# A change to a kernel

A Trainium2 kernel in Tile for eight cores. Each change is traced through the code before it is run; then its result is given, and at the end why.

## The kernel

This version passes the check below.

~~~python
import ml_dtypes
import numpy as np
import concourse.bass as bass
import concourse.tile as tile
from concourse import mybir
from concourse.kernels.custom_comms.mesh import tile_mesh_allgather_device
BF = mybir.dt.bfloat16
F32 = mybir.dt.float32
ALU = mybir.AluOpType
AF = mybir.ActivationFunctionType
AX = mybir.AxisListType
def input_shard_spec():
    return {"L0_attn_tokens": (("core_a", "core_b", "hbm"), None, None)}
def _consts():
    c = np.zeros((128, 674), np.float32)
    f = np.zeros((128, 146), np.float32)
    c[:, :128] = np.eye(128)
    for p in range(128):
        hh = p // 16
        par, s = hh % 2, hh // 2
        for m in range(2):
            c[p, 128 + 16 * m + 8 * par + 4 * m + s] = 1.0
        c[p, 160 + p // 64] = 1.0
        f[p, par] = 1.0
    for g in range(4):
        for h in range(4):
            f[:, 2 + 4 * g + h] = 1.0 if h < g else 0.0
    f[:, 18:146] = 1.0
    f[:, 18:146:16] = 0.0
    for i in range(4):
        for p in range(128):
            c[2 * i + p // 64, 162 + 128 * i + p] = 1.0
    return c.astype(ml_dtypes.bfloat16), f
def kernel(tc, ins, outs):
    nc = tc.nc
    x = ins["L0_attn_tokens"]
    Wqg = ins["L0_attn_Wqg"]
    Wkv = ins["L0_attn_Wkv"]
    Wout = ins["L0_attn_Wout"]
    out = outs[0]
    V, S, P, T = nc.vector, nc.scalar, nc.gpsimd, nc.tensor
    NB, TB, NT = 2, 4, 8
    NE = 18
    cc_, ff_ = _consts()
    ctab = nc.inline_tensor(cc_, name="ctab")
    ftab = nc.inline_tensor(ff_, name="ftab")
    fT_dram = nc.dram_tensor("fT_dram", [NB, 2, 8, 512], BF)
    cT_dram = nc.dram_tensor("cT_dram", [16, 1024], BF)
    import contextlib
    with contextlib.ExitStack() as ctx:
        def pool(name, bufs, **k):
            return ctx.enter_context(tc.tile_pool(name=name, bufs=bufs, **k))
        cp = pool("const", 1)
        wp = pool("w", 1)
        pp = pool("work", 2)
        ps_sim = pool("pssim", 2, space=bass.MemoryType.PSUM)
        ps_gu = pool("psgu", 2, space=bass.MemoryType.PSUM)
        ps_ag = pool("psag", 1, space=bass.MemoryType.PSUM)
        ps_ac = pool("psac", 1, space=bass.MemoryType.PSUM)
        def small(shape, dtype, name):
            return ps_ag.tile(shape, dtype, name=name, tag="ag")
        x_sb = cp.tile([128, NT, 256], BF, name="x_sb")
        xv = x.rearrange("b (t p) c -> p (b t) c", p=128)
        cst = cp.tile([128, 674], BF, name="cst")
        fst = cp.tile([128, 146], F32, name="fst")
        wqg = pp.tile([128, 2, 16, 80], BF, name="wqg", tag="vs")
        wkv = pp.tile([128, 2, 16, 80], BF, name="wkv", tag="evk", bufs=1)
        bias_bc = cp.tile([128, 16], BF, name="bias_bc")
        nc.sync.dma_start(out=x_sb[:, 0:2, :], in_=xv[:, 0:2, :])
        nc.scalar.dma_start(out=x_sb[:, 2:4, :], in_=xv[:, 2:4, :])
        nc.sync.dma_start(out=cst[:], in_=ctab[:, :])
        nc.sync.dma_start(out=fst[:], in_=ftab[:, :])
        nc.gpsimd.dma_start(out=wkv[:], in_=Wkv.rearrange("(k p) (h d) -> p k h d", p=128, d=80))
        nc.gpsimd.dma_start(out=wqg[:], in_=Wqg.rearrange("(k p) (h d) -> p k h d", p=128, d=80))
        nc.sync.dma_start(out=x_sb[:, 4:8, :], in_=xv[:, 4:8, :])
        nc.sync.dma_start(out=bias_bc[:], in_=ins["L0_ffn_e_bias"][:].partition_broadcast(128))
        rwT = cp.tile([128, 2, 16], BF, name="rwT")
        nc.sync.dma_start_transpose(rwT[:], ins["L0_ffn_router_weight"][:, :])
        xraw = pp.tile([128, 2, 1024], BF, name="xraw", tag="fbc", bufs=1)
        nc.sync.dma_start_transpose(xraw[:], x.rearrange("b n c -> (b n) c"))
        gT = wp.tile([128, 2, NE * 128], BF, name="gT")
        uT = wp.tile([128, 2, NE * 128], BF, name="uT")
        dT = wp.tile([128, NE, 256], BF, name="dT")
        gw = ins["L0_ffn_gate_w"].rearrange("e i h -> (e i) h")
        uw = ins["L0_ffn_up_w"].rearrange("e i h -> (e i) h")
        dw = ins["L0_ffn_down_w"].rearrange("e h i -> (e h) i")
        nc.sync.dma_start_transpose(gT[:, :, 2048:2304], ins["L0_ffn_sh_gate_w"][:, :])
        nc.sync.dma_start_transpose(uT[:, :, 2048:2304], ins["L0_ffn_sh_up_w"][:, :])
        nc.sync.dma_start_transpose(gT[:, :, 0:2048], gw)
        nc.sync.dma_start_transpose(uT[:, :, 0:2048], uw)
        nc.sync.dma_start_transpose(dT[:, 0:16, :].rearrange("p e h -> p (e h)"), dw)
        nc.sync.dma_start_transpose(dT[:, 16:18, :], ins["L0_ffn_sh_down_w"][:, :])
        wo = wp.tile([128, 8, 256], BF, name="wo")
        wov = Wout.rearrange("(i c par d) n -> c par d i n", c=2, par=2, d=64)
        for c in range(2):
            for par in range(2):
                nc.sync.dma_start(out=wo[64 * c:64 * c + 64, 4 * par:4 * par + 4, :], in_=wov[c, par])
        warm = cp.tile([128, 1], F32, name="warm")
        V.memset(warm[:], 0.0)
        S.activation(warm[:], warm[:], AF.Silu)
        ident = cst[:, 0:128]
        sel = cst[:, 128:162]
        ones = cp.tile([128, 128], BF, name="ones")
        V.memset(ones[:], 1.0)
        e8 = cst[0:8, 162:674].rearrange("p (i c) -> p i c", c=128)
        mask = [fst[:, 0:1], fst[:, 1:2]]
        tri = fst[:, 2:18]
        scan0 = fst[:, 18:146]
        wq = cp.tile([128, 2, 256], BF, name="wq")
        wk = cp.tile([128, 2, 256], BF, name="wk")
        wg = wp.tile([128, 2, 2, 512], BF, name="wg")
        for k in range(2):
            P.tensor_copy(wq[:, k, :].rearrange("p (h d) -> p h d", d=16), wqg[:, k, :, 0:16])
            P.tensor_copy(wk[:, k, :].rearrange("p (h d) -> p h d", d=16), wkv[:, k, :, 0:16])
            for par in range(2):
                P.tensor_copy(wg[:, k, par, :].rearrange("p (h d) -> p h d", d=64), wqg[:, k, par::2, 16:80])
        I32 = mybir.dt.int32
        def rsqrt(y, xin, n):
            t = pp.tile([128, n], F32, name="nt%d" % n)
            V.tensor_scalar(t[:].bitcast(I32), xin.bitcast(I32), 1, None, ALU.arith_shift_right)
            V.tensor_scalar(y.bitcast(I32), t[:].bitcast(I32), -1.0, 1597463007.0, ALU.mult, ALU.add)
            for _ in range(2):
                V.tensor_tensor(t[:], y, y, ALU.mult)
                V.scalar_tensor_tensor(t[:], t[:], -0.5, xin, ALU.mult, ALU.mult)
                V.scalar_tensor_tensor(y, t[:], 1.5, y, ALU.add, ALU.mult)
        mv = cp.tile([128, NT, 2], F32, name="mv")
        rstd = cp.tile([128, NT], F32, name="rstd")
        vare = cp.tile([128, NT], F32, name="vare")
        xnT = cp.tile([128, 2, 1024], BF, name="xnT")
        def ln(b):
            ts4 = slice(4 * b, 4 * b + 4)
            for t in range(4 * b, 4 * b + 4):
                st = pp.tile([128, 6], F32, name="st")
                V.bn_stats(st[:], x_sb[:, t, :])
                V.bn_aggr(mv[:, t, :], st[:])
            V.tensor_scalar(vare[:, ts4], mv[:, ts4, 1], 1e-5, None, ALU.add)
            rsqrt(rstd[:, ts4], vare[:, ts4], 4)
            for t in range(4 * b, 4 * b + 4):
                xn = pp.tile([128, 256], BF, name="xn")
                V.tensor_scalar(xn[:], x_sb[:, t, :], mv[:, t, 0:1], rstd[:, t:t + 1], ALU.subtract, ALU.mult)
                pt = ps_gu.tile([128, 2, 128], BF, name="pt", tag="gu")
                for k in range(2):
                    T.transpose(pt[:, k, :], xn[:, k * 128:(k + 1) * 128], ident)
                S.copy(xnT[:, :, t * 128:(t + 1) * 128], pt[:])
        def router():
            lg = small([128, NT + 1, 16], F32, "lg")
            for t in range(NT):
                for k in range(2):
                    T.matmul(lg[:, t, :], xraw[:, k, t * 128:(t + 1) * 128], rwT[:, k, :], start=(k == 0), stop=(k == 1))
            for k in range(2):
                T.matmul(lg[:, NT, :], ones[:], rwT[:, k, :], start=(k == 0), stop=(k == 1))
            n = [0]
            def r3(a, b_=16):
                n[0] += 1
                return cp.tile([128, NT, a, b_] if b_ != 16 else [128, NT, a], F32, name="rt%d" % n[0])
            lgs = cp.tile([128, NT + 1, 16], F32, name="lgs")
            V.tensor_copy(lgs[:], lg[:])
            a0 = r3(16)
            V.tensor_tensor(a0[:], mv[:, :, 0:1].broadcast_to([128, NT, 16]), lgs[:, NT:NT + 1, :].broadcast_to([128, NT, 16]), ALU.mult)
            V.tensor_tensor(a0[:], lgs[:, 0:NT, :], a0[:], ALU.subtract)
            V.tensor_tensor(a0[:], a0[:], rstd[:].unsqueeze(2).broadcast_to([128, NT, 16]), ALU.mult)
            th = r3(16)
            S.activation(th[:], a0[:], AF.Tanh, scale=0.5)
            sc = r3(16)
            V.tensor_scalar(sc[:], th[:], 0.5, 0.5, ALU.mult, ALU.add)
            sb_ = r3(16)
            V.tensor_tensor(sb_[:], sc[:], bias_bc[:].unsqueeze(1).broadcast_to([128, NT, 16]), ALU.add)
            s4 = sb_[:].rearrange("p t (g e) -> p t g e", e=4)
            mx, mn = r3(4, 2), r3(4, 2)
            V.tensor_tensor(mx[:], s4[:, :, :, 0:2], s4[:, :, :, 2:4], ALU.max)
            V.tensor_tensor(mn[:], s4[:, :, :, 0:2], s4[:, :, :, 2:4], ALU.min)
            t1, t2, t3 = r3(4, 1), r3(4, 1), r3(4, 1)
            V.tensor_tensor(t1[:], mx[:, :, :, 0:1], mx[:, :, :, 1:2], ALU.max)
            V.tensor_tensor(t2[:], mx[:, :, :, 0:1], mx[:, :, :, 1:2], ALU.min)
            V.tensor_tensor(t3[:], mn[:, :, :, 0:1], mn[:, :, :, 1:2], ALU.max)
            V.tensor_tensor(t2[:], t2[:], t3[:], ALU.max)
            V.tensor_tensor(t1[:], t1[:], t2[:], ALU.add)
            gs = t1[:].rearrange("p t g o -> p t (g o)")
            ga = gs.unsqueeze(2).broadcast_to([128, NT, 4, 4])
            gb = gs.unsqueeze(3).broadcast_to([128, NT, 4, 4])
            gt, ge = r3(4, 4), r3(4, 4)
            V.tensor_tensor(gt[:], ga, gb, ALU.is_gt)
            V.tensor_tensor(ge[:], ga, gb, ALU.is_equal)
            V.tensor_tensor(ge[:].rearrange("p t g h -> p t (g h)"), ge[:].rearrange("p t g h -> p t (g h)"), tri.unsqueeze(1).broadcast_to([128, NT, 16]), ALU.mult)
            V.tensor_tensor(gt[:], gt[:], ge[:], ALU.add)
            rk = r3(4, 1)
            V.tensor_reduce(rk[:].rearrange("p t g o -> p (t g o)"), gt[:].rearrange("p t g h -> p (t g) h"), AX.X, ALU.add)
            V.tensor_scalar(rk[:], rk[:], 1.5, None, ALU.is_lt)
            ms = r3(16)
            V.tensor_tensor(ms[:].rearrange("p t (g e) -> p t g e", e=4), s4, rk[:].broadcast_to([128, NT, 4, 4]), ALU.mult)
            m8 = r3(8)
            for t in range(NT):
                V.max(m8[:, t, :], ms[:, t, :])
            thr = m8[:, :, 3:4].broadcast_to([128, NT, 16])
            sg, se = r3(16), r3(16)
            V.tensor_tensor(sg[:], ms[:], thr, ALU.is_gt)
            V.tensor_tensor(se[:], ms[:], thr, ALU.is_equal)
            need = cp.tile([128, NT], F32, name="need")
            V.tensor_reduce(need[:], sg[:], AX.X, ALU.add)
            V.tensor_scalar(need[:], need[:], -1.0, 4.5, ALU.mult, ALU.add)
            pe = r3(16)
            V.tensor_tensor_scan(pe[:].rearrange("p t e -> p (t e)"), scan0, se[:].rearrange("p t e -> p (t e)"), 0.0, ALU.mult, ALU.add)
            V.tensor_tensor(pe[:], pe[:], need[:].unsqueeze(2).broadcast_to([128, NT, 16]), ALU.is_lt)
            V.tensor_tensor(se[:], se[:], pe[:], ALU.mult)
            V.tensor_tensor(sg[:], sg[:], se[:], ALU.add)
            V.tensor_tensor(sc[:], sc[:], sg[:], ALU.mult)
            sm = cp.tile([128, NT], F32, name="sm")
            V.tensor_reduce(sm[:], sc[:], AX.X, ALU.add)
            V.tensor_scalar(sm[:], sm[:], 1e-20, None, ALU.add)
            V.reciprocal(sm[:], sm[:])
            V.tensor_scalar(sm[:], sm[:], 2.5, None, ALU.mult)
            cb = cp.tile([128, NT, 16], BF, name="cb")
            V.tensor_tensor(cb[:], sc[:], sm[:].unsqueeze(2).broadcast_to([128, NT, 16]), ALU.mult)
            cbt.append(cb)
        cbt = []
        def turn(dst, src, n):
            tT = small([n, 512], BF, "tT")
            for t in range(4):
                T.transpose(tT[:, t * 128:(t + 1) * 128], src(t), ident)
            S.copy(dst[:], tT[:])
        def router2(b):
            cTs = pp.tile([16, 512], BF, name="cTs")
            turn(cTs, lambda t: cbt[0][:, 4 * b + t, :], 16)
            nc.sync.dma_start(out=cT_dram[:, 512 * b:512 * b + 512], in_=cTs[:])
        rr = [0]
        def evac(out_, in_):
            rr[0] += 1
            if rr[0] % 2:
                S.copy(out_, in_)
            else:
                V.tensor_copy(out_, in_)
        st_ = {}
        def proj_qk(b):
            cols = slice(512 * b, 512 * b + 512)
            qT = pp.tile([128, 2, 512], BF, name="qT")
            kT = [pp.tile([128, 2, 512], BF, name="kT%d" % i) for i in range(2)]
            qk2 = pp.tile([128, 2, 2, 512], BF, name="qk2", tag="ev2", bufs=1)
            qsq, ksq = qk2[:, 0], qk2[:, 1]
            for m in range(2):
                pk = ps_sim.tile([128, 2, 512], F32, name="pk", tag="sim")
                for w, i in ((wq, 0), (wk, 1)):
                    for k in range(2):
                        T.matmul(pk[:, i, :], w[:, k, m * 128:(m + 1) * 128], xnT[:, k, cols], start=(k == 0), stop=(k == 1))
                S.copy(qT[:, m, :], pk[:, 0, :])
                S.activation(ksq[:, m, :], pk[:, 1, :], AF.Square)
                V.tensor_scalar(kT[0][:, m, :], pk[:, 1, :], mask[0], None, ALU.mult)
                V.tensor_scalar(kT[1][:, m, :], pk[:, 1, :], mask[1], None, ALU.mult)
                P.tensor_tensor(qsq[:, m, :], qT[:, m, :], qT[:, m, :], ALU.mult)
            ss = small([128, 2, TB, 16], F32, "ss")
            for i, sq in ((0, qsq), (1, ksq)):
                for t in range(TB):
                    for m in range(2):
                        T.matmul(ss[:, i, t, :], sq[:, m, t * 128:(t + 1) * 128], sel[:, 16 * m:16 * m + 16], start=(m == 0), stop=(m == 1))
            nrm = pp.tile([128, 3, TB * 16], F32, name="nrm")
            V.tensor_copy(nrm[:, 0:2, :], ss[:].rearrange("p i t h -> p i (t h)"))
            st_[b] = dict(qT=qT, kT=kT, nrm=nrm)
        def proj_v(b, t):
            if t == 0:
                st_[b]["vs"] = pp.tile([128, TB, 1024], BF, name="vs")
            vs = st_[b]["vs"]
            nrm = st_[b]["nrm"]
            toks = slice(512 * b + 128 * t, 512 * b + 128 * t + 128)
            pv = ps_sim.tile([128, 2, 512], F32, name="pv", tag="sim")
            for par in range(2):
                for k in range(2):
                    T.matmul(pv[:, par, :], xnT[:, k, toks], wkv[:, k, par::2, 16:80], start=(k == 0), stop=(k == 1))
            S.copy(vs[:, t, :], pv[:].rearrange("p a d -> p (a d)"))
            vq = pp.tile([128, 16, 64], BF, name="vq", bufs=1)
            (V if t % 2 else P).tensor_tensor(vq[:].rearrange("p h d -> p (h d)"), vs[:, t, :], vs[:, t, :], ALU.mult)
            V.tensor_reduce(nrm[:, 2, 16 * t:16 * t + 16], vq[:], AX.X, ALU.add)
        def norm_v(b):
            vs = st_[b]["vs"]
            nrm = st_[b]["nrm"]
            V.tensor_scalar(nrm[:], nrm[:], 1e-24, None, ALU.max)
            ry = pp.tile([128, 3, TB * 16], F32, name="ry")
            rsqrt(ry[:].rearrange("p i n -> p (i n)"), nrm[:].rearrange("p i n -> p (i n)"), 192)
            rr2 = pp.tile([128, 2, TB * 16], F32, name="rr2")
            V.tensor_tensor(rr2[:], ry[:, 0:2, :], ry[:, 0:2, :], ALU.mult)
            V.tensor_tensor(ry[:, 2, :], ry[:, 2, :], rr2[:, 1, :], ALU.mult)
            for t in range(TB):
                v3 = vs[:, t, :].rearrange("p (h d) -> p h d", d=64)
                (V if t % 2 == 0 else P).tensor_tensor(v3, v3, ry[:, 2, 16 * t:16 * t + 16].unsqueeze(2).broadcast_to([128, 16, 64]), ALU.mult)
            st_[b]["sq"] = rr2[:, 0, :].rearrange("p (t h) -> p t h", h=16)
        def proj_g(b, pr):
            cols = slice(512 * b, 512 * b + 512)
            par, i = pr // 4, pr % 4
            pg = ps_gu.tile([128, 512], F32, name="pg", tag="gu")
            for k in range(2):
                T.matmul(pg[:], wg[:, k, par, 128 * i:128 * i + 128], xnT[:, k, cols], start=(k == 0), stop=(k == 1))
            sl = pp.tile([128, 512], BF, name="sl")
            S.activation(sl[:], pg[:], AF.Silu)
            G = pp.tile([128, 512], BF, name="G", bufs=3)
            S.activation(G[:], sl[:], AF.Tanh)
            return G
        hs = {}
        late = []
        cbc = {}
        def moe(b, e):
            cols = slice(512 * b, 512 * b + 512)
            if e < 16 and e % 2 == 0:
                cb4 = pp.tile([128, 2, 512], BF, name="cb4", bufs=3)
                nc.sync.dma_start(out=cb4[:], in_=cT_dram[e:e + 2, cols].partition_broadcast(128))
                cbc[b] = cb4
            pgu = [ps_gu.tile([128, 512], F32, name="pgu", tag="gu") for _ in range(2)]
            for w, p_ in ((gT, pgu[0]), (uT, pgu[1])):
                for k in range(2):
                    T.matmul(p_[:], w[:, k, e * 128:(e + 1) * 128], xnT[:, k, cols], start=(k == 0), stop=(k == 1))
            sg = pp.tile([128, 512], BF, name="sgm")
            S.activation(sg[:], pgu[0][:], AF.Silu)
            h = pp.tile([128, 512], BF, name="h", bufs=24)
            if e < 16:
                tt = pp.tile([128, 512], BF, name="tt")
                V.tensor_tensor(tt[:], pgu[1][:], sg[:], ALU.mult)
                late.append(P.tensor_tensor(h[:], tt[:], cbc[b][:, e % 2, :], ALU.mult))
            else:
                V.tensor_tensor(h[:], pgu[1][:], sg[:], ALU.mult)
            hs[b, e] = h
        kinds = "CBBCBCBBCB"
        kc = [0]
        def sim(b, par, m, a, j):
            s = st_[b]
            qT, kT = s["qT"], s["kT"][par]
            pst = ps_sim.tile([128, 2, 512], F32, name="pst", tag="sim")
            for c in range(2):
                r = slice(32 * (2 * a + c), 32 * (2 * a + c) + 32)
                T.matmul(pst[:, c, :], kT[r, m, j * 128:(j + 1) * 128], qT[r, m, :], start=True, stop=True)
            A_ = pp.tile([128, 2, 512], BF, name="at", bufs=10)
            kind = kinds[kc[0] % len(kinds)]
            kc[0] += 1
            rl = pp.tile([128, 2, 512], BF, name="rl", bufs=3)
            if kind in "AD":
                V.tensor_scalar(rl[:], pst[:], 0.0, None, ALU.max)
            else:
                S.activation(rl[:], pst[:], AF.Relu)
            (V if kind in "AB" else P).tensor_tensor(A_[:], rl[:], rl[:], ALU.mult)
            return A_
        def aggr(b, par, m, a, at):
            s = st_[b]
            if par == 0 and m == 0 and a == 0:
                s["o1"] = pp.tile([128, 8, 512], BF, name="o1")
            if m == 0 and a == 0:
                s["rsq", par] = pp.tile([128, 4, 512], BF, name="rsq", bufs=1)
            o1, rsq, vs = s["o1"], s["rsq", par], s["vs"]
            pr = 4 * par + 2 * m + a
            G = proj_g(b, pr)
            pa = ps_ag.tile([128, 512], F32, name="pa", tag="ag")
            for j in range(TB):
                for c in range(2):
                    T.matmul(pa[64 * c:64 * c + 64, :], vs[:, j, (2 * pr + c) * 64:(2 * pr + c) * 64 + 64], at[j][:, c, :],
                             start=(j == 0), stop=(j == TB - 1))
            S.activation(rsq[:, 2 * m + a, :], pa[:], AF.Square)
            V.tensor_tensor(o1[:, pr, :], pa[:], G[:], ALU.mult)
        def fac(b, par):
            s = st_[b]
            rsq = s["rsq", par]
            sr = small([128, TB, 4, 2], F32, "sr")
            for t in range(TB):
                for i in range(4):
                    T.matmul(sr[:, t, i, :], rsq[:, i, t * 128:(t + 1) * 128], sel[:, 32:34], start=True, stop=True)
            sq = s["sq"][:, :, 8 * par:8 * par + 8]
            n0 = pp.tile([128, TB, 8], F32, name="n0")
            V.tensor_scalar(n0[:], sr[:].rearrange("p t i c -> p t (i c)"), 1e-37, None, ALU.max)
            y_ = pp.tile([128, TB, 8], F32, name="y_")
            rsqrt(y_[:].rearrange("p t i -> p (t i)"), n0[:].rearrange("p t i -> p (t i)"), 32)
            V.tensor_tensor(n0[:], n0[:], y_[:], ALU.mult)
            V.tensor_tensor(n0[:], n0[:], sq, ALU.mult)
            tn = pp.tile([128, TB, 8], F32, name="tn")
            S.activation(tn[:], n0[:], AF.Tanh)
            V.scalar_tensor_tensor(y_[:], sq, 1e12, y_[:], ALU.mult, ALU.min)
            Fb = pp.tile([128, TB, 8], BF, name="Fb")
            V.tensor_tensor(Fb[:], y_[:], tn[:], ALU.mult)
            s["Fb", par] = Fb
        def fac2(b, par, last):
            s = st_[b]
            Fb, o1 = s["Fb", par], s["o1"]
            fTs = pp.tile([8, 512], BF, name="fTs")
            if not last:
                turn(fTs, lambda t: Fb[:, t, :], 8)
            else:
                fT = ps_gu.tile([8, 512], BF, name="fT", tag="gu")
                for t in range(TB):
                    T.transpose(fT[:, t * 128:(t + 1) * 128], Fb[:, t, :], ident)
                V.tensor_copy(fTs[:], fT[:])
                for i in range(4):
                    fp = ps_gu.tile([128, 512], F32, name="fp", tag="gu")
                    T.matmul(fp[:], e8[:, i, :], fTs[:], start=True, stop=True)
                    V.tensor_tensor(o1[:, 4 * par + i, :], o1[:, 4 * par + i, :], fp[:], ALU.mult)
                return
            nc.sync.dma_start(out=fT_dram[b, par], in_=fTs[:])
            fbc = pp.tile([128, 4, 512], BF, name="fbc", tag="fbc", bufs=1)
            for c in range(2):
                nc.sync.dma_start(out=fbc[64 * c:64 * c + 64, :, :], in_=fT_dram[b, par, c::2, :].partition_broadcast(64))
            for i in range(4):
                P.tensor_tensor(o1[:, 4 * par + i, :], o1[:, 4 * par + i, :], fbc[:, i, :], ALU.mult)
        fin = {}
        def down_e(b, t, pc):
            tk = slice(t * 128, t * 128 + 128)
            for e in range(NE):
                T.matmul(pc, hs[b, e][:, tk], dT[:, e, :], start=(e == 0), stop=False)
        def down_o(b, t, pc, i0, i1):
            tk = slice(t * 128, t * 128 + 128)
            for i in range(i0, i1):
                T.matmul(pc, st_[b]["o1"][:, i, tk], wo[:, i, :], start=False, stop=(i == 7))
        def down_f(b, t, pc):
            if t == 0:
                fin[b] = cp.tile([128, TB, 256], BF, name="fin%d" % b)
            V.tensor_tensor(fin[b][:, t, :], pc, x_sb[:, 4 * b + t, :], ALU.add)
        pcs = {}
        def d0a(t):
            pcs[t] = ps_ac.tile([128, 256], F32, name="pc")[:]
            down_e(0, t, pcs[t])
        def d0b(t):
            down_o(0, t, pcs[t], 0, 8)
            down_f(0, t, pcs[t])
        gat = nc.dram_tensor("gat", [8, 128, TB * 256], BF)
        ov = out.rearrange("(r b) (t p) c -> b p r t c", b=NB, p=128)
        def send(cc, sem, dst, src):
            inc = cc.remote_dma_broadcast_einops(dst, src, remote_sem=sem, repeat="R p f -> S p R f")
            cc.wait_inc(sem, inc, acquire=[dst])
        def attention(b, fillers):
            order = [(par, m, a) for par in range(2) for m in range(2) for a in range(2)]
            total = sum(c for c, _ in fillers) or 1.0
            done = 0.0
            later = []
            n = 0
            for par, m, a in order:
                at = {}
                for j in range(TB):
                    at[j] = sim(b, par, m, a, j)
                    n += 1
                    while fillers and done < total * n / 32:
                        c, f = fillers.pop(0)
                        f()
                        done += c
                    for item in [l for l in later if l[0] <= n]:
                        later.remove(item)
                        item[1]()
                later.append((n + 2, lambda par=par, m=m, a=a, at=at: aggr(b, par, m, a, at)))
                if (m, a) == (1, 1):
                    later.append((n + 3, lambda par=par: fac(b, par)))
                    later.append((n + 6, lambda par=par: fac2(b, par, b == 1 and par == 1)))
            while fillers:
                fillers.pop(0)[1]()
            return [l[1] for l in later]
        ln(0)
        proj_qk(0)
        moe(0, 16)
        for t in range(TB):
            proj_v(0, t)
        norm_v(0)
        moe(0, 17)
        f0 = [(1.5, lambda: ln(1)), (0.5, router), (2.0, lambda: proj_qk(1)), (0.4, lambda: router2(0)), (0.4, lambda: router2(1))]
        f0 += [(1.05, lambda e=e: moe(0, e)) for e in range(8)]
        for t in range(TB):
            f0.append((1.05, lambda t=t: proj_v(1, t)))
            f0.append((1.05, lambda t=t: moe(0, 8 + t)))
        f0.append((0.3, lambda: norm_v(1)))
        f0 += [(1.05, lambda e=e: moe(0, e)) for e in range(12, 16)]
        rest = attention(0, f0)
        ev = [pp.tile([128, 8, 256], BF, name="ev%d" % t, tag=tg, bufs=1) for t, tg in enumerate(["ev0", "ev1", "ev2", "evk"])]
        with tc.collective(replica_groups=[list(range(8))], shared_outs=[gat[:, :, :]] + [e_[:] for e_ in ev], sems=1 + TB) as cc:
            tc.add_manual_dep(cc.barrier_signals[0], late[12].ins.name, mybir.DependencyInfo(mybir.DependencyClass.NoSync, mybir.DependencyReason.DATA), reason="late entry")
            def gather0():
                inc = cc.remote_dma_broadcast_einops(gat[:, :, :], fin[0][:].rearrange("p t c -> p (t c)"), remote_sem=cc.sems[0], repeat="R p f -> S R p f")
                cc.wait_inc(cc.sems[0], inc, acquire=[gat[:, :, :]])
            def store0():
                for r in range(8):
                    nc.sync.dma_start(out=ov[0, :, r, :, :], in_=gat[r].rearrange("p (t c) -> p t c", c=256))
            m1 = [(1.05, lambda e=e: moe(1, e)) for e in [16, 17] + list(range(16))]
            f1 = [(0.1, r) for r in rest] + m1[:4]
            for t in range(TB):
                f1 += [(2.5, lambda t=t: d0a(t)), m1[4 + 2 * t], (1.1, lambda t=t: d0b(t)), m1[5 + 2 * t]]
            f1 += [(0.0, gather0)] + m1[12:16] + [(0.0, store0)] + m1[16:]
            rest = attention(1, f1)
            ptile = [ps_sim.tile([128, 2, 512], F32, name="pcl", tag="sim") for _ in range(2)]
            pcl = [ptile[t // 2][:, t % 2, 0:256] for t in range(TB)]
            rest[0]()
            for t in range(2):
                down_e(1, t, pcl[t])
            rest[1]()
            for t in range(2, 4):
                down_e(1, t, pcl[t])
            for t in range(TB):
                down_o(1, t, pcl[t], 0, 4)
            rest[2]()
            for t in range(TB):
                down_o(1, t, pcl[t], 4, 8)
                down_f(1, t, pcl[t])
                send(cc, cc.sems[1 + t], ev[t][:], fin[1][:, t, :])
                nc.sync.dma_start(out=ov[1, :, :, t, :], in_=ev[t][:])
~~~

## The check

Each version is built for the chip and then run in the instruction-level simulator with its race detector on. The run must end, and the outputs must be finite and agree with the reference within bounds. A version can fail by a data race, a semaphore race, a deadlock, NaN or inf, wrong values, a read of memory that it has not written, or a refusal by the build. The simulator fills memory that was never written with NaN and refuses most reads of bytes that still belong to an earlier tile. Tile gives a tile its slot at its first write; tiles of one tag take their slots in the order in which the code first writes them, while other ready work may be reordered; a deadlock over slots is found when the kernel is built.

## Change 1, to the kernel above

~~~diff
--- before.py
+++ after.py
@@ -59,20 +59,19 @@
         ps_ac = pool("psac", 1, space=bass.MemoryType.PSUM)
         def small(shape, dtype, name):
             return ps_ag.tile(shape, dtype, name=name, tag="ag")
-        x_sb = cp.tile([128, NT, 256], BF, name="x_sb")
+        x_sb = [cp.tile([128, TB, 256], BF, name="x_sb%d" % b) for b in range(NB)]
         xv = x.rearrange("b (t p) c -> p (b t) c", p=128)
         cst = cp.tile([128, 674], BF, name="cst")
         fst = cp.tile([128, 146], F32, name="fst")
         wqg = pp.tile([128, 2, 16, 80], BF, name="wqg", tag="vs")
         wkv = pp.tile([128, 2, 16, 80], BF, name="wkv", tag="evk", bufs=1)
         bias_bc = cp.tile([128, 16], BF, name="bias_bc")
-        nc.sync.dma_start(out=x_sb[:, 0:2, :], in_=xv[:, 0:2, :])
-        nc.scalar.dma_start(out=x_sb[:, 2:4, :], in_=xv[:, 2:4, :])
+        nc.sync.dma_start(out=x_sb[0][:], in_=xv[:, 0:4, :])
         nc.sync.dma_start(out=cst[:], in_=ctab[:, :])
         nc.sync.dma_start(out=fst[:], in_=ftab[:, :])
         nc.gpsimd.dma_start(out=wkv[:], in_=Wkv.rearrange("(k p) (h d) -> p k h d", p=128, d=80))
-        nc.gpsimd.dma_start(out=wqg[:], in_=Wqg.rearrange("(k p) (h d) -> p k h d", p=128, d=80))
-        nc.sync.dma_start(out=x_sb[:, 4:8, :], in_=xv[:, 4:8, :])
+        nc.scalar.dma_start(out=wqg[:], in_=Wqg.rearrange("(k p) (h d) -> p k h d", p=128, d=80))
+        nc.sync.dma_start(out=x_sb[1][:], in_=xv[:, 4:8, :])
         nc.sync.dma_start(out=bias_bc[:], in_=ins["L0_ffn_e_bias"][:].partition_broadcast(128))
         rwT = cp.tile([128, 2, 16], BF, name="rwT")
         nc.sync.dma_start_transpose(rwT[:], ins["L0_ffn_router_weight"][:, :])
@@ -95,6 +94,11 @@
         for c in range(2):
             for par in range(2):
                 nc.sync.dma_start(out=wo[64 * c:64 * c + 64, 4 * par:4 * par + 4, :], in_=wov[c, par])
+        hot = cp.tile([128, 512], BF, name="hot")
+        P.memset(hot[:], 0.0)
+        for _ in range(14):
+            hp = ps_sim.tile([128, 2, 512], F32, name="hp", tag="sim")
+            T.matmul(hp[:, 0, :], hot[:, 0:128], hot[:], start=True, stop=True)
         warm = cp.tile([128, 1], F32, name="warm")
         V.memset(warm[:], 0.0)
         S.activation(warm[:], warm[:], AF.Silu)
@@ -109,11 +113,12 @@
         wq = cp.tile([128, 2, 256], BF, name="wq")
         wk = cp.tile([128, 2, 256], BF, name="wk")
         wg = wp.tile([128, 2, 2, 512], BF, name="wg")
-        for k in range(2):
-            P.tensor_copy(wq[:, k, :].rearrange("p (h d) -> p h d", d=16), wqg[:, k, :, 0:16])
-            P.tensor_copy(wk[:, k, :].rearrange("p (h d) -> p h d", d=16), wkv[:, k, :, 0:16])
-            for par in range(2):
-                P.tensor_copy(wg[:, k, par, :].rearrange("p (h d) -> p h d", d=64), wqg[:, k, par::2, 16:80])
+        P.tensor_copy(wk[:].rearrange("p k (h d) -> p k h d", d=16), wkv[:, :, :, 0:16])
+        P.tensor_copy(wq[:].rearrange("p k (h d) -> p k h d", d=16), wqg[:, :, :, 0:16])
+        def pack_g():
+            for k in range(2):
+                for par in range(2):
+                    P.tensor_copy(wg[:, k, par, :].rearrange("p (h d) -> p h d", d=64), wqg[:, k, par::2, 16:80])
         I32 = mybir.dt.int32
         def rsqrt(y, xin, n):
             t = pp.tile([128, n], F32, name="nt%d" % n)
@@ -131,13 +136,13 @@
             ts4 = slice(4 * b, 4 * b + 4)
             for t in range(4 * b, 4 * b + 4):
                 st = pp.tile([128, 6], F32, name="st")
-                V.bn_stats(st[:], x_sb[:, t, :])
+                V.bn_stats(st[:], x_sb[b][:, t - 4 * b, :])
                 V.bn_aggr(mv[:, t, :], st[:])
             V.tensor_scalar(vare[:, ts4], mv[:, ts4, 1], 1e-5, None, ALU.add)
             rsqrt(rstd[:, ts4], vare[:, ts4], 4)
             for t in range(4 * b, 4 * b + 4):
                 xn = pp.tile([128, 256], BF, name="xn")
-                V.tensor_scalar(xn[:], x_sb[:, t, :], mv[:, t, 0:1], rstd[:, t:t + 1], ALU.subtract, ALU.mult)
+                V.tensor_scalar(xn[:], x_sb[b][:, t - 4 * b, :], mv[:, t, 0:1], rstd[:, t:t + 1], ALU.subtract, ALU.mult)
                 pt = ps_gu.tile([128, 2, 128], BF, name="pt", tag="gu")
                 for k in range(2):
                     T.transpose(pt[:, k, :], xn[:, k * 128:(k + 1) * 128], ident)
@@ -154,63 +159,63 @@
                 n[0] += 1
                 return cp.tile([128, NT, a, b_] if b_ != 16 else [128, NT, a], F32, name="rt%d" % n[0])
             lgs = cp.tile([128, NT + 1, 16], F32, name="lgs")
-            V.tensor_copy(lgs[:], lg[:])
+            S.copy(lgs[:], lg[:])
             a0 = r3(16)
-            V.tensor_tensor(a0[:], mv[:, :, 0:1].broadcast_to([128, NT, 16]), lgs[:, NT:NT + 1, :].broadcast_to([128, NT, 16]), ALU.mult)
-            V.tensor_tensor(a0[:], lgs[:, 0:NT, :], a0[:], ALU.subtract)
-            V.tensor_tensor(a0[:], a0[:], rstd[:].unsqueeze(2).broadcast_to([128, NT, 16]), ALU.mult)
+            P.tensor_tensor(a0[:], mv[:, :, 0:1].broadcast_to([128, NT, 16]), lgs[:, NT:NT + 1, :].broadcast_to([128, NT, 16]), ALU.mult)
+            P.tensor_tensor(a0[:], lgs[:, 0:NT, :], a0[:], ALU.subtract)
+            P.tensor_tensor(a0[:], a0[:], rstd[:].unsqueeze(2).broadcast_to([128, NT, 16]), ALU.mult)
             th = r3(16)
             S.activation(th[:], a0[:], AF.Tanh, scale=0.5)
             sc = r3(16)
-            V.tensor_scalar(sc[:], th[:], 0.5, 0.5, ALU.mult, ALU.add)
+            P.tensor_scalar(sc[:], th[:], 0.5, 0.5, ALU.mult, ALU.add)
             sb_ = r3(16)
-            V.tensor_tensor(sb_[:], sc[:], bias_bc[:].unsqueeze(1).broadcast_to([128, NT, 16]), ALU.add)
+            P.tensor_tensor(sb_[:], sc[:], bias_bc[:].unsqueeze(1).broadcast_to([128, NT, 16]), ALU.add)
             s4 = sb_[:].rearrange("p t (g e) -> p t g e", e=4)
             mx, mn = r3(4, 2), r3(4, 2)
-            V.tensor_tensor(mx[:], s4[:, :, :, 0:2], s4[:, :, :, 2:4], ALU.max)
-            V.tensor_tensor(mn[:], s4[:, :, :, 0:2], s4[:, :, :, 2:4], ALU.min)
+            P.tensor_tensor(mx[:], s4[:, :, :, 0:2], s4[:, :, :, 2:4], ALU.max)
+            P.tensor_tensor(mn[:], s4[:, :, :, 0:2], s4[:, :, :, 2:4], ALU.min)
             t1, t2, t3 = r3(4, 1), r3(4, 1), r3(4, 1)
-            V.tensor_tensor(t1[:], mx[:, :, :, 0:1], mx[:, :, :, 1:2], ALU.max)
-            V.tensor_tensor(t2[:], mx[:, :, :, 0:1], mx[:, :, :, 1:2], ALU.min)
-            V.tensor_tensor(t3[:], mn[:, :, :, 0:1], mn[:, :, :, 1:2], ALU.max)
-            V.tensor_tensor(t2[:], t2[:], t3[:], ALU.max)
-            V.tensor_tensor(t1[:], t1[:], t2[:], ALU.add)
+            P.tensor_tensor(t1[:], mx[:, :, :, 0:1], mx[:, :, :, 1:2], ALU.max)
+            P.tensor_tensor(t2[:], mx[:, :, :, 0:1], mx[:, :, :, 1:2], ALU.min)
+            P.tensor_tensor(t3[:], mn[:, :, :, 0:1], mn[:, :, :, 1:2], ALU.max)
+            P.tensor_tensor(t2[:], t2[:], t3[:], ALU.max)
+            P.tensor_tensor(t1[:], t1[:], t2[:], ALU.add)
             gs = t1[:].rearrange("p t g o -> p t (g o)")
             ga = gs.unsqueeze(2).broadcast_to([128, NT, 4, 4])
             gb = gs.unsqueeze(3).broadcast_to([128, NT, 4, 4])
             gt, ge = r3(4, 4), r3(4, 4)
-            V.tensor_tensor(gt[:], ga, gb, ALU.is_gt)
-            V.tensor_tensor(ge[:], ga, gb, ALU.is_equal)
-            V.tensor_tensor(ge[:].rearrange("p t g h -> p t (g h)"), ge[:].rearrange("p t g h -> p t (g h)"), tri.unsqueeze(1).broadcast_to([128, NT, 16]), ALU.mult)
-            V.tensor_tensor(gt[:], gt[:], ge[:], ALU.add)
+            P.tensor_tensor(gt[:], ga, gb, ALU.is_gt)
+            P.tensor_tensor(ge[:], ga, gb, ALU.is_equal)
+            P.tensor_tensor(ge[:].rearrange("p t g h -> p t (g h)"), ge[:].rearrange("p t g h -> p t (g h)"), tri.unsqueeze(1).broadcast_to([128, NT, 16]), ALU.mult)
+            P.tensor_tensor(gt[:], gt[:], ge[:], ALU.add)
             rk = r3(4, 1)
             V.tensor_reduce(rk[:].rearrange("p t g o -> p (t g o)"), gt[:].rearrange("p t g h -> p (t g) h"), AX.X, ALU.add)
-            V.tensor_scalar(rk[:], rk[:], 1.5, None, ALU.is_lt)
+            P.tensor_scalar(rk[:], rk[:], 1.5, None, ALU.is_lt)
             ms = r3(16)
-            V.tensor_tensor(ms[:].rearrange("p t (g e) -> p t g e", e=4), s4, rk[:].broadcast_to([128, NT, 4, 4]), ALU.mult)
+            P.tensor_tensor(ms[:].rearrange("p t (g e) -> p t g e", e=4), s4, rk[:].broadcast_to([128, NT, 4, 4]), ALU.mult)
             m8 = r3(8)
             for t in range(NT):
                 V.max(m8[:, t, :], ms[:, t, :])
             thr = m8[:, :, 3:4].broadcast_to([128, NT, 16])
             sg, se = r3(16), r3(16)
-            V.tensor_tensor(sg[:], ms[:], thr, ALU.is_gt)
-            V.tensor_tensor(se[:], ms[:], thr, ALU.is_equal)
+            P.tensor_tensor(sg[:], ms[:], thr, ALU.is_gt)
+            P.tensor_tensor(se[:], ms[:], thr, ALU.is_equal)
             need = cp.tile([128, NT], F32, name="need")
             V.tensor_reduce(need[:], sg[:], AX.X, ALU.add)
-            V.tensor_scalar(need[:], need[:], -1.0, 4.5, ALU.mult, ALU.add)
+            P.tensor_scalar(need[:], need[:], -1.0, 4.5, ALU.mult, ALU.add)
             pe = r3(16)
             V.tensor_tensor_scan(pe[:].rearrange("p t e -> p (t e)"), scan0, se[:].rearrange("p t e -> p (t e)"), 0.0, ALU.mult, ALU.add)
-            V.tensor_tensor(pe[:], pe[:], need[:].unsqueeze(2).broadcast_to([128, NT, 16]), ALU.is_lt)
-            V.tensor_tensor(se[:], se[:], pe[:], ALU.mult)
-            V.tensor_tensor(sg[:], sg[:], se[:], ALU.add)
-            V.tensor_tensor(sc[:], sc[:], sg[:], ALU.mult)
+            P.tensor_tensor(pe[:], pe[:], need[:].unsqueeze(2).broadcast_to([128, NT, 16]), ALU.is_lt)
+            P.tensor_tensor(se[:], se[:], pe[:], ALU.mult)
+            P.tensor_tensor(sg[:], sg[:], se[:], ALU.add)
+            P.tensor_tensor(sc[:], sc[:], sg[:], ALU.mult)
             sm = cp.tile([128, NT], F32, name="sm")
             V.tensor_reduce(sm[:], sc[:], AX.X, ALU.add)
-            V.tensor_scalar(sm[:], sm[:], 1e-20, None, ALU.add)
+            P.tensor_scalar(sm[:], sm[:], 1e-20, None, ALU.add)
             V.reciprocal(sm[:], sm[:])
-            V.tensor_scalar(sm[:], sm[:], 2.5, None, ALU.mult)
+            P.tensor_scalar(sm[:], sm[:], 2.5, None, ALU.mult)
             cb = cp.tile([128, NT, 16], BF, name="cb")
-            V.tensor_tensor(cb[:], sc[:], sm[:].unsqueeze(2).broadcast_to([128, NT, 16]), ALU.mult)
+            P.tensor_tensor(cb[:], sc[:], sm[:].unsqueeze(2).broadcast_to([128, NT, 16]), ALU.mult)
             cbt.append(cb)
         cbt = []
         def turn(dst, src, n):
@@ -244,7 +249,10 @@
                 S.copy(qT[:, m, :], pk[:, 0, :])
                 S.activation(ksq[:, m, :], pk[:, 1, :], AF.Square)
                 V.tensor_scalar(kT[0][:, m, :], pk[:, 1, :], mask[0], None, ALU.mult)
-                V.tensor_scalar(kT[1][:, m, :], pk[:, 1, :], mask[1], None, ALU.mult)
+                if b == 0:
+                    S.activation(kT[1][:, m, :], pk[:, 1, :], AF.Copy, scale=mask[1])
+                else:
+                    V.tensor_scalar(kT[1][:, m, :], pk[:, 1, :], mask[1], None, ALU.mult)
                 P.tensor_tensor(qsq[:, m, :], qT[:, m, :], qT[:, m, :], ALU.mult)
             ss = small([128, 2, TB, 16], F32, "ss")
             for i, sq in ((0, qsq), (1, ksq)):
@@ -266,7 +274,10 @@
                     T.matmul(pv[:, par, :], xnT[:, k, toks], wkv[:, k, par::2, 16:80], start=(k == 0), stop=(k == 1))
             S.copy(vs[:, t, :], pv[:].rearrange("p a d -> p (a d)"))
             vq = pp.tile([128, 16, 64], BF, name="vq", bufs=1)
-            (V if t % 2 else P).tensor_tensor(vq[:].rearrange("p h d -> p (h d)"), vs[:, t, :], vs[:, t, :], ALU.mult)
+            if b == 0 and t % 2:
+                S.activation(vq[:].rearrange("p h d -> p (h d)"), pv[:].rearrange("p a d -> p (a d)"), AF.Square)
+            else:
+                V.tensor_tensor(vq[:].rearrange("p h d -> p (h d)"), vs[:, t, :], vs[:, t, :], ALU.mult)
             V.tensor_reduce(nrm[:, 2, 16 * t:16 * t + 16], vq[:], AX.X, ALU.add)
         def norm_v(b):
             vs = st_[b]["vs"]
@@ -279,7 +290,7 @@
             V.tensor_tensor(ry[:, 2, :], ry[:, 2, :], rr2[:, 1, :], ALU.mult)
             for t in range(TB):
                 v3 = vs[:, t, :].rearrange("p (h d) -> p h d", d=64)
-                (V if t % 2 == 0 else P).tensor_tensor(v3, v3, ry[:, 2, 16 * t:16 * t + 16].unsqueeze(2).broadcast_to([128, 16, 64]), ALU.mult)
+                (V if t < 3 else P).tensor_tensor(v3, v3, ry[:, 2, 16 * t:16 * t + 16].unsqueeze(2).broadcast_to([128, 16, 64]), ALU.mult)
             st_[b]["sq"] = rr2[:, 0, :].rearrange("p (t h) -> p t h", h=16)
         def proj_g(b, pr):
             cols = slice(512 * b, 512 * b + 512)
@@ -289,7 +300,7 @@
                 T.matmul(pg[:], wg[:, k, par, 128 * i:128 * i + 128], xnT[:, k, cols], start=(k == 0), stop=(k == 1))
             sl = pp.tile([128, 512], BF, name="sl")
             S.activation(sl[:], pg[:], AF.Silu)
-            G = pp.tile([128, 512], BF, name="G", bufs=3)
+            G = pp.tile([128, 512], BF, name="G", bufs=2)
             S.activation(G[:], sl[:], AF.Tanh)
             return G
         hs = {}
@@ -298,7 +309,7 @@
         def moe(b, e):
             cols = slice(512 * b, 512 * b + 512)
             if e < 16 and e % 2 == 0:
-                cb4 = pp.tile([128, 2, 512], BF, name="cb4", bufs=3)
+                cb4 = pp.tile([128, 2, 512], BF, name="cb4", bufs=2)
                 nc.sync.dma_start(out=cb4[:], in_=cT_dram[e:e + 2, cols].partition_broadcast(128))
                 cbc[b] = cb4
             pgu = [ps_gu.tile([128, 512], F32, name="pgu", tag="gu") for _ in range(2)]
@@ -307,7 +318,7 @@
                     T.matmul(p_[:], w[:, k, e * 128:(e + 1) * 128], xnT[:, k, cols], start=(k == 0), stop=(k == 1))
             sg = pp.tile([128, 512], BF, name="sgm")
             S.activation(sg[:], pgu[0][:], AF.Silu)
-            h = pp.tile([128, 512], BF, name="h", bufs=24)
+            h = pp.tile([128, 512], BF, name="h", bufs=23)
             if e < 16:
                 tt = pp.tile([128, 512], BF, name="tt")
                 V.tensor_tensor(tt[:], pgu[1][:], sg[:], ALU.mult)
@@ -315,7 +326,7 @@
             else:
                 V.tensor_tensor(h[:], pgu[1][:], sg[:], ALU.mult)
             hs[b, e] = h
-        kinds = "CBBCBCBBCB"
+        kinds = "CBBB"
         kc = [0]
         def sim(b, par, m, a, j):
             s = st_[b]
@@ -324,7 +335,7 @@
             for c in range(2):
                 r = slice(32 * (2 * a + c), 32 * (2 * a + c) + 32)
                 T.matmul(pst[:, c, :], kT[r, m, j * 128:(j + 1) * 128], qT[r, m, :], start=True, stop=True)
-            A_ = pp.tile([128, 2, 512], BF, name="at", bufs=10)
+            A_ = pp.tile([128, 2, 512], BF, name="at", bufs=12)
             kind = kinds[kc[0] % len(kinds)]
             kc[0] += 1
             rl = pp.tile([128, 2, 512], BF, name="rl", bufs=3)
@@ -404,7 +415,7 @@
         def down_f(b, t, pc):
             if t == 0:
                 fin[b] = cp.tile([128, TB, 256], BF, name="fin%d" % b)
-            V.tensor_tensor(fin[b][:, t, :], pc, x_sb[:, 4 * b + t, :], ALU.add)
+            V.tensor_tensor(fin[b][:, t, :], pc, x_sb[b][:, t, :], ALU.add)
         pcs = {}
         def d0a(t):
             pcs[t] = ps_ac.tile([128, 256], F32, name="pc")[:]
@@ -418,44 +429,42 @@
             inc = cc.remote_dma_broadcast_einops(dst, src, remote_sem=sem, repeat="R p f -> S p R f")
             cc.wait_inc(sem, inc, acquire=[dst])
         def attention(b, fillers):
-            order = [(par, m, a) for par in range(2) for m in range(2) for a in range(2)]
             total = sum(c for c, _ in fillers) or 1.0
             done = 0.0
             later = []
             n = 0
-            for par, m, a in order:
-                at = {}
-                for j in range(TB):
-                    at[j] = sim(b, par, m, a, j)
-                    n += 1
-                    while fillers and done < total * n / 32:
-                        c, f = fillers.pop(0)
-                        f()
-                        done += c
-                    for item in [l for l in later if l[0] <= n]:
-                        later.remove(item)
-                        item[1]()
-                later.append((n + 2, lambda par=par, m=m, a=a, at=at: aggr(b, par, m, a, at)))
-                if (m, a) == (1, 1):
-                    later.append((n + 3, lambda par=par: fac(b, par)))
-                    later.append((n + 6, lambda par=par: fac2(b, par, b == 1 and par == 1)))
+            for par in range(2):
+                for m in range(2):
+                    at = {}
+                    for j in range(TB):
+                        for a in range(2):
+                            at[j, a] = sim(b, par, m, a, j)
+                        n += 1
+                        for item in [l for l in later if l[0] <= n]:
+                            later.remove(item)
+                            item[1]()
+                        while fillers and done < total * n / 16:
+                            c, f = fillers.pop(0)
+                            f()
+                            done += c
+                    later.append((n + 1, lambda par=par, m=m, at=at: [aggr(b, par, m, a, [at[j, a] for j in range(TB)]) for a in range(2)]))
+                    if m == 1:
+                        later.append((n + 2, lambda par=par: fac(b, par)))
+                        later.append((n + 4, lambda par=par: fac2(b, par, b == 1 and par == 1)))
             while fillers:
                 fillers.pop(0)[1]()
             return [l[1] for l in later]
         ln(0)
         proj_qk(0)
-        moe(0, 16)
         for t in range(TB):
             proj_v(0, t)
         norm_v(0)
+        moe(0, 16)
+        pack_g()
+        ln(1)
         moe(0, 17)
-        f0 = [(1.5, lambda: ln(1)), (0.5, router), (2.0, lambda: proj_qk(1)), (0.4, lambda: router2(0)), (0.4, lambda: router2(1))]
-        f0 += [(1.05, lambda e=e: moe(0, e)) for e in range(8)]
-        for t in range(TB):
-            f0.append((1.05, lambda t=t: proj_v(1, t)))
-            f0.append((1.05, lambda t=t: moe(0, 8 + t)))
-        f0.append((0.3, lambda: norm_v(1)))
-        f0 += [(1.05, lambda e=e: moe(0, e)) for e in range(12, 16)]
+        f0 = [(0.5, router), (4.0, lambda: proj_qk(1)), (1.05, lambda: proj_v(1, 0)), (1.05, lambda: proj_v(1, 1)), (0.4, lambda: router2(0)), (0.4, lambda: router2(1)), (1.05, lambda: proj_v(1, 2)), (1.05, lambda: proj_v(1, 3)), (0.3, lambda: norm_v(1))]
+        f0 += [(1.05, lambda e=e: moe(0, e)) for e in range(16)]
         rest = attention(0, f0)
         ev = [pp.tile([128, 8, 256], BF, name="ev%d" % t, tag=tg, bufs=1) for t, tg in enumerate(["ev0", "ev1", "ev2", "evk"])]
         with tc.collective(replica_groups=[list(range(8))], shared_outs=[gat[:, :, :]] + [e_[:] for e_ in ev], sems=1 + TB) as cc:
~~~

### Trace

**Step 1. The diff, hunk by hunk.**
- `x_sb` becomes two tiles `[128, 4, 256]`; their loads are one DMA each on sync. The `wqg` load moves from gpsimd to scalar.
- New `hot` (1024 bytes) and 14 matmuls into `hp`, tag `sim`.
- `wq`/`wk` packing becomes one copy each; the `wg` packing moves into `pack_g()`.
- `ln` and `down_f` index `x_sb[b]`.
- Router: `lgs` copy goes to S, most V operations to P.
- `proj_qk(0)` makes `kT[1]` on S; `proj_v` squares on S for b=0 odd t; `norm_v` splits 3:1.
- Buffers: `G` 3→2, `cb4` 3→2, `h` 24→23, `at` 10→12; `kinds` becomes `"CBBB"`.
- `attention` runs both `a` per `j`, 16 steps; start order and `f0` are rewritten.

**Step 2. Names and indices of `x_sb`.** `ln(1)` runs t=4..7 and reads `x_sb[1][:, t - 4 * b, :]`, so 0..3. `down_f` reads `x_sb[b][:, t, :]`, t=0..3. `xv` orders its middle dimension as `(b t)`, so 0:4 is batch 0 and 4:8 is batch 1. No use of the old form remains.

**Step 3. Can the scalar queue load `wqg`?** The Trainium skill, on DMA, ties casting to the GpSimd queue, so a float32 `Wqg` would be refused on scalar. The name `setup_float32` raises that question. Yet `x`, `Wout` and the expert weights already enter BF tiles through sync, which cannot cast either, so those arrive as bf16. The dtype of `Wqg` itself is not printed; it very likely matches them, and a small doubt stays.

**Step 4. Space.** Growth is +1024 (`hot`) +4096 (`at`) −1024 (`G`) −2048 (`cb4`) −1024 (`h`) = +1024 bytes per partition. The total is near the limit, so it is added up, padded to 32 bytes.
- const: `x_sb` 4096, `cst` 1376, `fst` 608, `bias_bc`+`rwT`+`warm` 128, `ones` 256, `wq`+`wk` 2048, `mv`+`rstd`+`vare` 128, `xnT` 4096, `lgs` 576, `rt*` 6400, `need`+`sm`+`cb` 320, `fin` 4096, `hot` 1024: 25152.
- w: 3·9216 + 4096 + 4096 = 35840.
- work: `vs` 16384, `evk` 5120, `fbc` 4096, `nt*` 1856, `st` 64, `xn` 1024, `cTs` 2048, `qT` 4096, `kT` 8192, `ev2` 4096, `nrm` 1536, `vq` 2048, `ry` 1536, `rr2` 1024, `sl` 2048, `G` 2048, `cb4` 4096, `sgm` 2048, `h` 23552, `tt` 2048, `at` 24576, `rl` 6144, `o1` 16384, `rsq` 4096, `n0`/`y_`/`tn` 768, `Fb` 128, `fTs` 2048, `ev0`+`ev1` 8192: 151296.

The sum is 212288. The SBUF page gives about 208 KiB, about 212,800 bytes. About 500 bytes remain, unless the builder reserves more in unseen lines.

**Step 5. PSUM and the `hp` matmuls.** Tags use 4+2+1+1 = 8 banks, as before. Each `hp` writes one bank with `start=True`; nothing reads it, and `hot` is memset first. Trips 0, 1, 13 take alternating slots, all on PE with full rows. `pk` follows on the same tag and starts its own groups, so no zero sum leaks into it.

**Step 6. `wqg` and its slot.** Tag `vs` has two slots: `wqg`, `vs(0)`, `vs(1)`. `vs(1)` must wait for `pack_g`'s reads; `pack_g()` is called before `attention(0)`, and `proj_v(1, 0)` is a filler inside it. `wg` is first read by `proj_g` in the first `aggr`, later still.

**Step 7. Router on P.** Does any P operand lie in PSUM? `lg` is read only by `S.copy(lgs[:], lg[:])`; all P inputs are `cp` tiles. Reductions, `max`, the scan and the reciprocal remain on V. Patterns have at most four dimensions. The Trainium skill does not list which compare operations GpSimd takes; it does say elementwise work runs there, slower. P-to-P dependencies across Q7 cores do not arise, since each operation stays on its partition. `mv` and `rstd` for both batches exist, because `ln(1)` precedes `attention`.

**Step 8. S operations.** `AF.Copy, scale=mask[1]` takes a `[128,1]` fp32 pointer, which the ScalarE page allows; the result is the masked key as before. `AF.Square` reads `pv` in fp32 rather than the rounded `vs`, a difference at bf16 rounding. `P` never reads `pv`.

**Step 9. `attention`, by hand.** Each (par, m) makes eight `at`. At n=4 an `aggr` pair is queued for 5; n=5 adds two sims, then runs it: ten live against 12 slots. par 0, m=1 ends at n=8: aggr 9, fac 10, fac2 12. par 1, m=0 aggr is at 13, after `fac` has read `rsq`, whose single slot is then free. At n=16, entries 17, 18, 20 stay: three in `rest`, matching `rest[0]`, `rest[1]`, `rest[2]`. In `attention(1)`, n=1 runs the old three first, again with ten `at` live. Closures bind `par`, `m`, `at`.

**Step 10. Do router results arrive before use?** `f0` totals 26.6, 1.66 per step. n=1 runs `router` and `proj_qk(1)`; n=4 reaches `router2(0)`; the first `aggr` is at n=5. Tag `ag` goes `lg`, `ss`, `tT`, `pa`, `pa`, `tT`. `tT` needs `cb`, which after the copy into `lgs` is computed from `cp` tiles only. Every `moe` with e<16 follows both `router2`.

**Step 11. `h` at 23: a slot deadlock?** 18 tiles for batch 0, then `m1[0..4]` make 23. `m1[5]` is the 24th and needs an `h` of batch 0, read until `d0a(3)`, which the code places later. The stalled product holds `tt`, and three `moe` calls later both `gu` slots are held. Does `d0a(3)` need `gu`, `tt` or `h`? It needs `pc`, freed by `down_f(0, 2, ...)`, and `down_o`, which needs `o1` of batch 0. That was finished by `rest`, before these `moe` calls. The chain runs on PE and V free of the stalled tags, and other ready work may pass a stalled instruction. No cycle forms.

**Step 12. `cb4` and `G` at 2.** A `cb4` pair is freed by its two products; at the stall of step 11 the third waits, and `d0a(3)` does not need it. `G` is freed by each `o1` product in order, and the next `pa` follows it.

**Step 13. Collective.** `late[12]` is still `moe(0, 12)` on P. `evk` and `ev2` predecessors are last used in `attention(0)`. `gather0` still follows `d0b(3)`.

**Step 14. Weighing.** No certain fault stands. The remaining doubts are the about 500 spare bytes, the dtype of `Wqg` on scalar, and compare operations on P, all refusals by the build. The riskiest new access is the 24th `h`, closed by `down_o(0, t, pcs[t], 0, 8)` depending only on finished batch 0 tiles. A pass is forecast.

Verdict before the run: it passes the check (chance of passing: 80 in 100).

### Result

The version was refused by the build.

~~~text
AssertionError: tensor_tensor on nc.gpsimd: max with in0 dt.float32, in1 dt.float32 and out dt.float32 has no Pool-engine datapath: with a floating-point out the Pool engine runs only pow, or add, subtract and mult on floating-point inputs (neuron-cc: NCC_IBIR766 "the Pool engine only supports pow/add/subtract/mult for float TensorTensor", or NCC_IXCG966 / NCC_IXCG083 when in0 is a 32- or 64-bit integer); use nc.vector.tensor_tensor
~~~

## Trying a fix

Step 7 moved the router to P and left open which compare operations GpSimd takes; that is where the fault lies. The message's `max` with three float32 operands is `P.tensor_tensor(mx[:], ..., ALU.max)`, the first such call in `router()`. Its rule also rejects ten later calls: `mn`, `t1`, both writes of `t2` and `t3` by extremes, `gt`, `ge`, `sg`, `se`, `pe` by comparisons.

~~~diff
--- before.py
+++ after.py
@@ -173,11 +173,11 @@
             s4 = sb_[:].rearrange("p t (g e) -> p t g e", e=4)
             mx, mn = r3(4, 2), r3(4, 2)
-            P.tensor_tensor(mx[:], s4[:, :, :, 0:2], s4[:, :, :, 2:4], ALU.max)
-            P.tensor_tensor(mn[:], s4[:, :, :, 0:2], s4[:, :, :, 2:4], ALU.min)
+            V.tensor_tensor(mx[:], s4[:, :, :, 0:2], s4[:, :, :, 2:4], ALU.max)
+            V.tensor_tensor(mn[:], s4[:, :, :, 0:2], s4[:, :, :, 2:4], ALU.min)
             t1, t2, t3 = r3(4, 1), r3(4, 1), r3(4, 1)
-            P.tensor_tensor(t1[:], mx[:, :, :, 0:1], mx[:, :, :, 1:2], ALU.max)
-            P.tensor_tensor(t2[:], mx[:, :, :, 0:1], mx[:, :, :, 1:2], ALU.min)
-            P.tensor_tensor(t3[:], mn[:, :, :, 0:1], mn[:, :, :, 1:2], ALU.max)
-            P.tensor_tensor(t2[:], t2[:], t3[:], ALU.max)
+            V.tensor_tensor(t1[:], mx[:, :, :, 0:1], mx[:, :, :, 1:2], ALU.max)
+            V.tensor_tensor(t2[:], mx[:, :, :, 0:1], mx[:, :, :, 1:2], ALU.min)
+            V.tensor_tensor(t3[:], mn[:, :, :, 0:1], mn[:, :, :, 1:2], ALU.max)
+            V.tensor_tensor(t2[:], t2[:], t3[:], ALU.max)
             P.tensor_tensor(t1[:], t1[:], t2[:], ALU.add)
             gs = t1[:].rearrange("p t g o -> p t (g o)")
@@ -185,6 +185,6 @@
             gb = gs.unsqueeze(3).broadcast_to([128, NT, 4, 4])
             gt, ge = r3(4, 4), r3(4, 4)
-            P.tensor_tensor(gt[:], ga, gb, ALU.is_gt)
-            P.tensor_tensor(ge[:], ga, gb, ALU.is_equal)
+            V.tensor_tensor(gt[:], ga, gb, ALU.is_gt)
+            V.tensor_tensor(ge[:], ga, gb, ALU.is_equal)
             P.tensor_tensor(ge[:].rearrange("p t g h -> p t (g h)"), ge[:].rearrange("p t g h -> p t (g h)"), tri.unsqueeze(1).broadcast_to([128, NT, 16]), ALU.mult)
             P.tensor_tensor(gt[:], gt[:], ge[:], ALU.add)
@@ -199,6 +199,6 @@
             thr = m8[:, :, 3:4].broadcast_to([128, NT, 16])
             sg, se = r3(16), r3(16)
-            P.tensor_tensor(sg[:], ms[:], thr, ALU.is_gt)
-            P.tensor_tensor(se[:], ms[:], thr, ALU.is_equal)
+            V.tensor_tensor(sg[:], ms[:], thr, ALU.is_gt)
+            V.tensor_tensor(se[:], ms[:], thr, ALU.is_equal)
             need = cp.tile([128, NT], F32, name="need")
             V.tensor_reduce(need[:], sg[:], AX.X, ALU.add)
@@ -206,5 +206,5 @@
             pe = r3(16)
             V.tensor_tensor_scan(pe[:].rearrange("p t e -> p (t e)"), scan0, se[:].rearrange("p t e -> p (t e)"), 0.0, ALU.mult, ALU.add)
-            P.tensor_tensor(pe[:], pe[:], need[:].unsqueeze(2).broadcast_to([128, NT, 16]), ALU.is_lt)
+            V.tensor_tensor(pe[:], pe[:], need[:].unsqueeze(2).broadcast_to([128, NT, 16]), ALU.is_lt)
             P.tensor_tensor(se[:], se[:], pe[:], ALU.mult)
             P.tensor_tensor(sg[:], sg[:], se[:], ALU.add)
~~~

All eleven `tensor_tensor` calls outside the named Pool operations return to V, where the earlier kernel ran them; every one left on P adds, subtracts or multiplies floats. No tile or slot count changes, and Tile orders the new handovers between P and V. The `is_lt` on `rk` is a `tensor_scalar`, which the message does not name, so it stays on P with some doubt. The about 500 spare bytes and the 23 slots of `h` were not yet tested. A pass is likelier than not. Chance of passing: 75 in 100.

The patched version passed the check.

The pass confirms that the build accepts the float add, subtract and mult calls left on P, and the `is_lt` on `rk` as a Pool `tensor_scalar`; it does not test the ten later calls one by one, nor was the patched version run on a chip. The patch cures the fault and gives up GpSimd for eleven router operations. The tiles fit, and the 23 slots of `h` caused no deadlock.

## Why change 1 failed

The deciding rule comes from the build's message: with a floating-point output, a Pool `tensor_tensor` may be pow, or add, subtract or mult on floating-point inputs. Before the change the router's extremes and comparisons ran on `V`, and the Pool `tensor_tensor` calls of the kernel all used `ALU.mult`, so no call broke the rule.

On a chip. The build refuses this version, so no program exists and nothing reaches a chip.

The trace in hindsight. Step 7 left the deciding question open. It asked whether a P operand lay in PSUM and counted dimensions, then conceded that it had no list of the compare operations GpSimd takes. Its doubt covered compares only; `ALU.max` and `ALU.min` were not weighed, and they come first. Step 14 kept compares on P as a remaining doubt, yet forecast a pass at 80 and named the 24th `h` as the riskiest access; the patched version passes with `h` at 23.

The printed diff showed max, min, `is_gt`, `is_equal` and `is_lt` newly on P with fp32 tiles, while the passing kernel's Pool `tensor_tensor` calls use `ALU.mult` alone. The message names the legal operations; before the run, that contrast marked the hunk as the riskiest.

Step 4's space total and step 11's slot argument led to the right forecast for the rest of the change: the patched version alters no tile and no buffer count, and it passes.

To carry over. When a change moves `tensor_tensor` operations with a floating-point output from VectorE to GpSimd, check each ALU operation by name: the build's message allows only pow, or add, subtract and mult on floating-point inputs, so a `tensor_tensor` max, min or compare with such an output must stay on VectorE. The rule is for `tensor_tensor`: the `is_lt` on `rk`, a `tensor_scalar`, was accepted on P.
